# A change to a kernel

A Trainium2 kernel in raw Bass. Each change is traced through the code before it is run; then its result is given, and at the end why.

## The inputs

From the reference program:

~~~python
kernel_name = 'mk_decoder_postln_d1_seqx_r8_329ef3'
~~~

The reference program's inputs, by name, type and shape:

~~~text
x: float32 [4, 256, 256]
ctx_1024: float32 [4, 256, 128]
L0_attn_Wq: float32 [256, 256]
L0_attn_bq: float32 [256]
L0_attn_Wk: float32 [256, 256]
L0_attn_bk: float32 [256]
L0_attn_Wv: float32 [256, 256]
L0_attn_bv: float32 [256]
L0_attn_Wo: float32 [256, 256]
L0_attn_bo: float32 [256]
L0_attn_Wi: float32 [256, 1]
L0_attn_bi: float32 [1]
L0_xattn_in_proj_w: float32 [256, 128]
L0_xattn_conv_w: float32 [256, 4]
L0_xattn_conv_b: float32 [256]
L0_xattn_x_proj_w: float32 [40, 256]
L0_xattn_dt_proj_w: float32 [256, 8]
L0_xattn_dt_proj_b: float32 [256]
L0_xattn_A_log: float32 [256, 16]
L0_xattn_D: float32 [256]
L0_ffn_router_w: float32 [256, 8]
L0_ffn_router_b: float32 [8]
L0_ffn_expert_w: float32 [8, 256, 256]
L0_ffn_expert_b: float32 [8, 256]
L0_ffn_out_w: float32 [256, 256]
L0_ffn_out_b: float32 [256]
~~~

## The kernel

This version passes the check below. Parts that the changes do not touch are left out, as marked.

~~~python
from contextlib import ExitStack
import numpy as np
import concourse.bass as bass
from concourse import mybir
F32 = mybir.dt.float32
F32R = mybir.dt.float32r
BF16 = mybir.dt.bfloat16
ALU = mybir.AluOpType
ACT = mybir.ActivationFunctionType
AX = mybir.AxisListType
P = 128
B, S, H = 4, 256, 256
DC = 128
TOK = B * S
NT = TOK // P
HC = H // P
# ... lines 17 to 20 left out
SLOTS = 52
PAIRS = NH // 2
SC = 2 * SLOTS
NS, TAPS, DR = 16, 4, 8
E = 8
HALF = TOK // 2
HT = NT // 2
# ... lines 28 to 33 stand in the diff
    [0, P, 2 * P, 2, 1, HPC, SLOTS, 2 * S, 2, 2, E * E, P]).tolist()
def decoder_layer(nc, ctxT, pkA, dtpT, pkC, xT, x, wq, wk, wv, wo, rows, headones, sel, bo, ob, ew, rw, ow, eb, rb, out):
    with ExitStack() as ctx:
# ... lines 37 to 40 left out
        def sem(name):
            return ctx.enter_context(nc.semaphore(name))
        psS = psum("psS", [P, 4, 512])
        psB = psum("psB", [P, 512])
        psA = psum("psA", [P, 3, 512])
# ... lines 46 to 50 left out
        ew_in = [s_xT[:, q, :] for q in range(2)]
        s_eb = s_xT[BIAS:P, :, :].rearrange("p m t -> p (m t)")
        ge = s_xT[:, :, :].rearrange("p m (h t) -> p (m h) t", h=2)
        s_x = sb("s_x", [P, NT, H])
        xb, zt, x2b = s_x, s_x, s_x
        s_wq = sb("s_wq", [P, HC, H])
        s_ow = s_wq
# ... lines 58 to 60 left out
        cmb, y3 = s_wk, s_wv
        ho_eb = sb("ho_eb", [P, E * H], F32R)
        ho_r = ho_eb[0:NH, 0:NH * SLOTS].rearrange("p (m s) -> p m s", m=HC)
        eb_st = ho_eb[BIAS:P, :]
        s_sel = sb("s_sel", [P, 2 * NS, P], BF16)
        s_bo = sb("s_bo", [P, H])
        s_ob = sb("s_ob", [P, H])
        ew_hi = sb("ew_hi", [P, HC, E * H], F32R)
        ew_lo = sb("ew_lo", [P, HC, E * H], F32R)
        s_rw = sb("s_rw", [P, HC, E])
        rw_hi = sb("rw_hi", [P, HC, E], F32R)
        rw_lo = sb("rw_lo", [P, HC, E], F32R)
        s_rb = sb("s_rb", [P, E])[BIAS:P, :]
        rb_st = sb("rb_st", [P, E], F32R)[BIAS:P, :]
        ones2 = c[BIAS:P, C_ON2:C_ON2 + P]
        ones2r = sb("ones2r", [P, P], F32R)[BIAS:P, :]
        ident = c[:, C_ID:C_ID + P]
# ... lines 78 to 84 left out
        ysum, yg = xc[:, 0, :].rearrange("p (e l) -> p e l", e=2), xc[:, 1, :].rearrange("p (e l) -> p e l", e=2)
# ... lines 86 to 120 left out
        OT = sb("OT", [P, HC, P])
        x1 = sb("x1", [P, NT, H])
        x2, fin = x1, x1
        st = sb("st", [P, 6])
        mv1, mv2, mv3 = (sb(f"mv{i}", [P, NT, 2]) for i in (1, 2, 3))
        ve1, ve2, ve3 = (sb(f"ve{i}", [P, NT]) for i in (1, 2, 3))
        rs1, rs2, rs3 = (sb(f"rs{i}", [P, NT]) for i in (1, 2, 3))
        mhalf = sb("mhalf", [P, NT])
        x2h = sb("x2h", [P, HT, HC, P], F32R)
        x2l = sb("x2l", [P, HT, HC, P], F32R)
        lg = sb("lg", [P, HT, E])
        cmp1 = imp[:, 0:HT * E * E].rearrange("p (t i j) -> p t i j", t=HT, i=E)
        cmp2 = imp[:, 512:512 + HT * E * E].rearrange("p (t i j) -> p t i j", t=HT, i=E)
        rk8 = sb("rk8", [P, HT, E])
        lm = sb("lm", [P, HT])
        ls = sb("ls", [P, HT, E])
        le = sb("le", [P, HT, E])
# ... lines 138 to 140 left out
        cT = OT
        names = ["ctxT", "pkA", "dtpT", "pkC", "xT", "x", "wq", "wk", "wv", "wo", "rows", "ho", "sel", "bo", "ob",
                 "rw", "rb", "ow", "eb"]
        L = {n: sem("ld_" + n) for n in names}
# ... lines 145 to 147 left out
        aexp_ok, aneg_ok, diag_ok, prep_ok = (sem(n) for n in ("aexp_ok", "aneg_ok", "diag_ok", "prep_ok"))
        imp_mm, imp_ok, impc_mm, onehot_ok, qt_mm, qt_ok = (sem(n) for n in ("imp_mm", "imp_ok", "impc_mm", "onehot_ok", "qt_mm", "qt_ok"))
        xsel_mm, xs_ok, kt_mm, v_mm, bdk_ok, vbd_ok, ho_ok = (sem(n) for n in ("xsel_mm", "xs_ok", "kt_mm", "v_mm", "bdk_ok", "vbd_ok", "ho_ok"))
        score_mm, max_ok, mT_mm, mTn_ok, shift_mm, probs_ok, pT_mm, pT_ok, av_mm, on_ok, oT_mm, oT_ok, wo_mm = (
            sem(n) for n in ("score_mm", "max_ok", "mT_mm", "mTn_ok", "shift_mm", "probs_ok", "pT_mm", "pT_ok", "av_mm",
                             "on_ok", "oT_mm", "oT_ok", "wo_mm"))
        xb_ok, y1_ok, mv1_ok, rs1_ok, x1_ok, zt_ok, z_ok = (sem(n) for n in ("xb_ok", "y1_ok", "mv1_ok", "rs1_ok", "x1_ok", "zt_ok", "z_ok"))
        b_mm, bb_ok, c_mm, dA_ok, dBu_ok, scan_ok, prod_ok, psm_ok, sum_mm = (
            sem(n) for n in ("b_mm", "bb_ok", "c_mm", "dA_ok", "dBu_ok", "scan_ok", "prod_ok", "psm_ok", "sum_mm"))
        ysum_ok, yg_ok, yT_mm, y2_ok, rs2_ok, x2_ok, x2T_mm, x2h_ok, x2l_ok, x2b_ok = (
            sem(n) for n in ("ysum_ok", "yg_ok", "yT_mm", "y2_ok", "rs2_ok", "x2_ok", "x2T_mm", "x2h_ok", "x2l_ok", "x2b_ok"))
# ... lines 159 to 169 stand in the diff
        @block.sync
        def _(sp):
            for dst, src, n in ((a[:], pkA, "pkA"), (s_ctxT[:], ctxT, "ctxT"), (s_xT[:], xT, "xT"),
                                (s_dtpT[32:32 + DR, :], dtpT, "dtpT"), (s_x[:], x, "x"), (s_sel[:], sel, "sel"),
                                (s_wk[:], wk, "wk"), (s_wv[:], wv, "wv"), (s_wo[:], wo, "wo")):
                sp.dma_start(dst, src).then_inc(L[n], 16)
            sp.wait_ge(qt_mm, 4)
            sp.dma_start(s_ow[:], ow).then_inc(L["ow"], 16)
# ... lines 178 to 188 left out
        def _(pe):
# ... lines 190 to 221 left out
            def bcast_b(k, j):
                hb, n = k // NPAIR, 2 * (k % NPAIR) + j
                if 2 * k + j >= 1:
                    pe.wait_ge(bb_ok, 2 * k + j)
                pe.matmul(psB[:, :], s_sel[:, n, :], stack[:, hb * 512:(hb + 1) * 512],
                          start=True, stop=True).then_inc(b_mm, 1)
            def bcast_c(k):
                hb, p = k // NPAIR, k % NPAIR
                if k >= 1:
                    pe.wait_ge(prod_ok, 2 * k)
                for j in range(2):
                    mm = pe.matmul(psS[:, 2 + j, :], s_sel[:, NS + 2 * p + j, :], stack[:, hb * 512:(hb + 1) * 512],
                                   start=True, stop=True)
                mm.then_inc(c_mm, 1)
            def skip_sum(hb):
                for e in range(2):
                    if hb == 1:
                        pe.wait_ge(ysum_ok, e + 1)
                    pe.matmul(yps[e], diagD[:, e, :], u[:, e, hb * 512:(hb + 1) * 512], start=True, stop=False)
            def state_sum(k, e):
                pe.wait_ge(psm_ok, 2 * k + e + 1)
                pe.matmul(yps[e], ident, psm[:, e, :], start=False, stop=k % NPAIR == NPAIR - 1).then_inc(sum_mm, 1)
            def scores(un):
                b, t = un // 2, un
                if un >= 1:
                    pe.wait_ge(pT_ok, un)
                for m in range(HC):
                    mm = pe.matmul(psA[:, m, 0:HPC * SLOTS], QT[:, m, t * P:(t + 1) * P],
                                   bdK[:, m * B + b, :, :], start=True, stop=True)
# ... lines 251 to 258 stand in the diff
                for m in range(HC):
                    mm = pe.matmul(psA[:, m, 0:HPC * SLOTS], mTn[:, :], ho_r[:, m, :], start=False, stop=True,
                                   skip_group_check=True)
                mm.then_inc(shift_mm, 1)
            def probs_turn(un):
                pe.wait_ge(probs_ok, un + 1)
                for j in range(PAIRS):
                    mm = pe.transpose(psA[0:SC, j // 4, (j % 4) * P:(j % 4 + 1) * P], Pm[:, j, :], ident)
# ... lines 267 to 272 stand in the diff
                mm.then_inc(av_mm, 1)
            def out_turn(un):
                pe.wait_ge(on_ok, un + 1)
                for m in range(HC):
                    mm = pe.transpose(psA[:, 2, m * P:(m + 1) * P], On[:, m * P:(m + 1) * P], ident)
                mm.then_inc(oT_mm, 1)
            def out_proj(un):
                pe.wait_ge(oT_ok, un + 1)
                for m in range(HC):
                    mm = pe.matmul(psA[:, 2, 256:512], OT[:, m, :], s_wo[:, m, :], start=m == 0, stop=m == HC - 1)
                mm.then_inc(wo_mm, 1)
# ... lines 284 to 326 left out
            for m in range(HC):
                dst = psA[:, 2, m * B * SLOTS:(m + 1) * B * SLOTS]
# ... lines 329 to 333 left out
            for b in range(B):
                dst = psA[0:SC, b // 2, (b % 2) * H:(b % 2 + 1) * H]
# ... lines 336 to 340 left out
            pe.wait_ge(L["sel"], 16)
            pe.wait_ge(imp_ok, 2)
            bcast_b(0, 0)
            bcast_b(0, 1)
            pe.wait_ge(delta_ok, 2)
# ... lines 346 to 402 stand in the diff
                    for xx in (x2h, x2l):
                        for ww in (rw_hi, rw_lo):
# ... lines 405 to 458 stand in the diff
                                (s_bo[:], bo, "bo"), (s_rw[:], rw, "rw"), (s_rb, rb, "rb"), (s_ob[:], ob, "ob")):
                act.dma_start(dst, src).then_inc(L[n], 16)
            def exps(k, e):
                hb, p = k // NPAIR, k % NPAIR
# ... lines 463 to 470 left out
            def copy_b(k, j):
                act.wait_ge(b_mm, 2 * k + j + 1)
                if k >= 2:
                    act.wait_ge(dBu_ok, 2 * (k - 1))
                act.copy(Bb[:, k % 2, j * 512:(j + 1) * 512], psB[:, :]).then_inc(bb_ok, 1)
# ... lines 476 to 493 left out
            for n in range(2):
                act.wait_ge(xdbl_mm, n + 1)
                cols = slice(n * 512, (n + 1) * 512)
                act.copy(stack[:, cols], psS[:, n, :]).then_inc(part1_ok, 1)
                act.copy(dtl[32:32 + DR, cols], psS[32:32 + DR, n, :]).then_inc(dtl_ok, 1)
            for n in range(2):
                act.wait_ge(rest_ok, n + 1)
                cols = slice(n * 512, (n + 1) * 512)
# ... lines 502 to 514 left out
            for d in range(2):
                act.copy(xs[:, :, :, d, :], sel_in)
                act.copy(occ[:, :, d, :], psA[0:1, 0, 0:B * SLOTS].rearrange("p (b s) -> p b s", s=SLOTS)).then_inc(xs_ok, 1)
            copy_b(0, 0)
            copy_b(0, 1)
            act.wait_ge(delta_ok, 2)
# ... lines 521 to 605 stand in the diff
            def link(ins):
                steps[0] += 1
                ins.then_inc(dve_step, 1)
                dve.wait_ge(dve_step, steps[0])
# ... lines 610 to 678 left out
            def keys_values():
# ... lines 680 to 691 left out
                dve.tensor_copy(Vbd[:, :, :, HD:HD + 1],
                                c[0:SC, C_VD:C_VD + 2].unsqueeze(1).unsqueeze(3).to_broadcast([SC, B * PAIRS, 2, 1])
                                ).then_inc(vbd_ok, 1)
# ... lines 695 to 700 stand in the diff
                dve.wait_ge(c_mm, k + 1)
                dve.wait_ge(scan_ok, 2 * k + e + 1)
                dve.tensor_tensor(hs[:, e, :], hs[:, e, :], cps.rearrange("p n l -> p (n l)"), ALU.mult).then_inc(prod_ok, 1)
            def add_pair(k, e):
                dve.wait_ge(prod_ok, 2 * k + e + 1)
                if k >= 1:
                    dve.wait_ge(sum_mm, 2 * (k - 1) + e + 1)
                dve.tensor_tensor(psm[:, e, :], hs[:, e, 0:512], hs[:, e, 512:1024], ALU.add).then_inc(psm_ok, 1)
            def score_max(un):
                dve.wait_ge(score_mm, un + 1)
                if un >= 1:
                    dve.wait_ge(mT_mm, un)
                dve.tensor_reduce(mx[:, :].rearrange("p (m h) -> p m h", m=HC),
                                  psA[:, 0:2, 0:HPC * SLOTS].rearrange("p m (h s) -> p m h s", s=SLOTS), AX.X, ALU.max
                                  ).then_inc(max_ok, 1)
            def normalise(un):
# ... lines 717 to 722 stand in the diff
                                  rden[:, :].unsqueeze(2).to_broadcast([P, NH, HD]), ALU.mult).then_inc(on_ok, 1)
            def moments(y, mv, done):
                link(dve.bn_stats(st[:, :], y))
                dve.bn_aggr(mv, st[:, :]).then_inc(done, 1)
            def residual1(t):
                dve.wait_ge(wo_mm, t + 1)
                dve.wait_ge(xb_ok, t + 1)
                dve.tensor_tensor(x1[:, t, :], psA[:, 2, 256:512], xb[:, t, :], ALU.add).then_inc(y1_ok, 1)
                dve.wait_ge(y1_ok, t + 1)
                moments(x1[:, t, :], mv1[:, t, :], mv1_ok)
            def norm1(t):
                dve.wait_ge(rs1_ok, t + 1)
                dve.tensor_scalar(x1[:, t, :], x1[:, t, :], mv1[:, t, 0:1], rs1[:, t:t + 1], ALU.subtract,
                                  ALU.mult).then_inc(x1_ok, 1)
            def gate_z(t):
                dve.wait_ge(zt_ok, t + 1)
                dve.scalar_tensor_tensor(zt[:, t, :], zt[:, t, :], 1.0, x1[:, t, :], ALU.add, ALU.mult).then_inc(z_ok, 1)
            def gated(hb, e):
                dve.wait_ge(ysum_ok, 2 * hb + e + 1)
                dve.wait_ge(z_ok, 4 * (hb + 1))
                if hb == 1:
                    dve.wait_ge(yT_mm, HT)
                dve.scalar_tensor_tensor(yg[:, e, :].rearrange("p (b l) -> p b l", b=2),
# ... lines 746 to 778 stand in the diff
                dve.wait_ge(rs2_ok, t + 1)
# ... lines 780 to 792 stand in the diff
                tri8 = c[:, C_TR8:C_TR8 + E * E].rearrange("p (i j) -> p i j", i=E).unsqueeze(1).to_broadcast([P, HT, E, E])
                link(dve.tensor_reduce(lm[:, :], lg[:, :, :], AX.X, ALU.max))
                dve.tensor_tensor(ls[:, :, :], lg[:, :, :], lm[:, :].unsqueeze(2).to_broadcast([P, HT, E]),
                                  ALU.subtract).then_inc(ls_ok, 1)
                dve.tensor_tensor(cmp1, over, own, ALU.is_gt)
                link(dve.tensor_tensor(cmp2, over, own, ALU.is_equal))
# ... lines 799 to 813 stand in the diff
                for h in range(2):
                    x_ = 2 * q + h
                    g, src = gates[:, t, x_:x_ + 1], ge[:, i % 4, h * H:(h + 1) * H]
                    if x_ == 0:
                        link(dve.tensor_scalar(o, src, g, None, ALU.mult))
                    else:
                        ins = dve.scalar_tensor_tensor(o, src, g, o, ALU.mult, ALU.add)
                        if h == 0:
                            link(ins)
                ins.then_inc(mix_ok, 1)
                dve.wait_ge(mix_ok, i + 1)
# ... lines 825 to 859 stand in the diff
            def link(ins):
# ... lines 861 to 870 stand in the diff
            pool.memset(onescol[:, :], 1.0).then_inc(prep_ok, 1)
            pool.wait_ge(prep_ok, 1)
            pool.wait_ge(L["bo"], 16)
            for k in range(ITER):
                hb = k // NPAIR
                for e in range(2):
                    pool.wait_ge(du_ok, e + 1)
                    pool.wait_ge(bb_ok, 2 * k + 2)
                    if k >= 1:
                        pool.wait_ge(scan_ok, 2 * (k - 1) + e + 1)
                    pool.tensor_tensor(dBu[:, e, :].rearrange("p (j l) -> p j l", j=2),
# ... lines 882 to 914 stand in the diff
    tri = np.concatenate([(j[None, :] < (q * P + p)[:, None]) for q in range(2)], 1).astype(np.float32)
    mask8 = (p[:, None] // HD == np.arange(HPC)[None, :]).astype(np.float32)
    iota = np.broadcast_to(np.arange(SLOTS, dtype=np.float32), (P, SLOTS))
# ... lines 918 to 921 left out
    ones2 = np.zeros((P, P), np.float32)
# ... lines 923 to 930 left out
    return np.eye(P, dtype=np.float32), mask8, iota, tri, own, own * weight[:, None], tri8, ones2, headones.reshape(NH, HC, -1), sel
# ... lines 932 to 939 left out
    ident, mask8, iota, tri, own, weight, tri8, ones2, headones, sel = constants()
# ... lines 941 to 953 left out
    eb, rb = np.zeros((64, E * H), np.float32), np.zeros((64, E), np.float32)
    eb[0] = eb[32] = ff["expert_b"].reshape(-1)
    rb[0] = rb[32] = ff["router_b"]
# ... lines 957 to 962 left out
        ow=chunked(ff["out_w"]), eb=eb, rb=rb)
# ... lines 964 to 973 left out
~~~

## The check

Each version is built for the chip and then run in the instruction-level simulator with its race detector on. The run must end, and the outputs must be finite and agree with the reference within bounds. A version can fail by a data race, a semaphore race, a deadlock, NaN or inf, wrong values, a read of memory that it has not written, or a refusal by the build. The simulator fills memory that was never written with NaN and refuses most reads of bytes that still belong to an earlier tile. The race detector takes semaphore waits and drains, with what follows from them, as order. Queue order serves between TensorE's matmuls and transposes, except in the row-tile case below; on another engine it does not order a compute instruction's write after an earlier compute instruction's read, whatever the distance. It also counts as data races, when nothing orders them, two engines on one PSUM bank and 32-partition quadrant, reads included; two matmuls from different row tiles of one tiling mode into one bank and quadrant; and two Pool instructions in which different Q7 cores both read or both write the same 16 partitions, the cores being counted from each operand's start partition. A wait on an engine's compute instruction covers its earlier compute instructions. Most reads of SBUF or PSUM bytes last written under another tensor's name are refused, padding included.

## Change 1, to the kernel above

~~~diff
--- before.py
+++ after.py
@@ -28,6 +28,10 @@
 NPAIR = NS // 2
 ITER = 2 * NPAIR
 EPS = 1e-5
+MOE0 = NPAIR + 3
+PER_ITER = 2
+UNITS = HT * E // 2
+INLOOP = (ITER - MOE0) * PER_ITER
 BIAS = 64
 A_INP, A_CW, A_CB, A_XP, A_DTB, A_AL, A_D, A_END = np.cumsum([0, H, 2 * TAPS, 2, 2 * P, 2, 2 * NS, 2]).tolist()
 C_ID, C_WI, C_BQ, C_BI, C_M8, C_IOTA, C_TRI, C_VM, C_VD, C_TR8, C_ON2, C_END = np.cumsum(
@@ -159,11 +163,20 @@
         hi_ok, lo_ok, rt_mm, lg_ok, ls_ok, le_ok, gate_ok = (sem(n) for n in ("hi_ok", "lo_ok", "rt_mm", "lg_ok", "ls_ok", "le_ok", "gate_ok"))
         ex_mm, ge_ok, mix_ok, cT_mm, cT_ok, ow_mm, y3_ok, rs3_ok, fin_ok = (
             sem(n) for n in ("ex_mm", "ge_ok", "mix_ok", "cT_mm", "cT_ok", "ow_mm", "y3_ok", "rs3_ok", "fin_ok"))
-        mv2_ok, mv3_ok, ewh_ok, ewl_ok = (sem(n) for n in ("mv2_ok", "mv3_ok", "ewh_ok", "ewl_ok"))
+        mv2_ok, mv3_ok, ewh_ok, ewl_ok, ebh_ok, ebl_ok, top_ok = (
+            sem(n) for n in ("mv2_ok", "mv3_ok", "ewh_ok", "ewl_ok", "ebh_ok", "ebl_ok", "top_ok"))
         ew_ld = [sem(f"ld_ew{q}") for q in range(4)]
         dve_step, pool_step, stored = sem("dve_step"), sem("pool_step"), sem("stored")
         X4 = [psS[:, 2 * e:2 * e + 2, :].rearrange("p n (b l) -> p (n b) l", b=2) for e in range(2)]
         yps = [psS[:, e, :] for e in range(2)]
+        def turned(t):
+            return (psA if t < HT else psS)[:, (t % HT) // 2, (t % 2) * H:(t % 2 + 1) * H]
+        def pair_end(t):
+            return t - t % 2 + 2
+        def logits(hb):
+            return psA[:, 2, 0:HT * E] if hb == 0 else psS[:, 2, 0:HT * E]
+        def expert_bank(i):
+            return psA[:, i % 2, :] if i < UNITS else (psS[:, 3, :], psA[:, 0, :], psA[:, 1, :], psS[:, 2, :])[i % 4]
         cps = psS[:, 2:4, :]
         out_t = out.rearrange("b (t p) h -> (b t) p h", p=P)
         block = ctx.enter_context(nc.Block())
@@ -251,8 +264,8 @@
                 mm.then_inc(score_mm, 1)
             def max_turn(un):
                 pe.wait_ge(max_ok, un + 1)
-                if un >= 1:
-                    pe.wait_ge(y1_ok, un)
+                if un >= 2:
+                    pe.wait_ge(oT_ok, un - 1)
                 pe.transpose(psA[0:NH, 2, 0:P], mx[:, :], ident).then_inc(mT_mm, 1)
             def shift(un):
                 pe.wait_ge(mTn_ok, un + 1)
@@ -267,6 +280,9 @@
                 mm.then_inc(pT_mm, 1)
             def mix_values(un):
                 pe.wait_ge(pT_ok, un + 1)
+                if un >= 1:
+                    pe.wait_ge(oT_ok, un)
+                    pe.wait_ge(y1_ok, un)
                 for j in range(PAIRS):
                     mm = pe.matmul(psA[:, 2, P + 34 * j:P + 34 * (j + 1)], PT[:, j, :],
                                    Vbd[:, (un // 2) * PAIRS + j, :, :], start=True, stop=True)
@@ -346,57 +362,37 @@
             bcast_c(0)
             pe.wait_ge(diag_ok, 1)
             skip_sum(0)
-            pe.wait_ge(bdk_ok, 1)
-            pe.wait_ge(vbd_ok, 1)
-            pe.wait_ge(ho_ok, 1)
-            pe.wait_ge(L["wo"], 16)
-            for k in range(ITER):
-                un, last = k // 2, k == ITER - 1
-                if k % 2 == 0:
-                    scores(un)
-                    if not last:
-                        bcast_b(k + 1, 0)
-                    max_turn(un)
-                    shift(un)
-                    state_sum(k, 0)
-                    bcast_b(k + 1, 1)
-                    probs_turn(un)
-                    bcast_c(k + 1)
-                    state_sum(k, 1)
-                    mix_values(un)
+            bcast_b(1, 0)
+            bcast_b(1, 1)
+            def y_turns(hb):
+                pe.wait_ge(yg_ok, 2 * (hb + 1))
+                if hb == 0:
+                    pe.wait_ge(pT_ok, NT)
                 else:
-                    if not last:
-                        bcast_b(k + 1, 0)
-                    out_turn(un)
-                    state_sum(k, 0)
-                    out_proj(un)
-                    if not last:
-                        bcast_b(k + 1, 1)
-                        bcast_c(k + 1)
-                    state_sum(k, 1)
-                    if k == NPAIR - 1:
-                        skip_sum(1)
-            def y_turn(t):
-                b, q = t // 2, t % 2
-                pe.wait_ge(yg_ok, 4 if b >= 2 else 2)
-                if t >= 2:
-                    pe.wait_ge(y2_ok, t - 1)
-                for e in range(2):
-                    mm = pe.transpose(psA[:, t % 2, e * P:(e + 1) * P], yg[:, e, (b % 2) * S + q * P:(b % 2) * S + (q + 1) * P], ident)
-                mm.then_inc(yT_mm, 1)
+                    pe.wait_ge(ysum_ok, 4)
+                for t in range(hb * HT, (hb + 1) * HT):
+                    b, q = t // 2, t % 2
+                    for e in range(2):
+                        mm = pe.transpose(turned(t)[:, e * P:(e + 1) * P],
+                                          yg[:, e, (b % 2) * S + q * P:(b % 2) * S + (q + 1) * P], ident)
+                    mm.then_inc(yT_mm, 1)
             def x2_turn(t):
                 pe.wait_ge(x2_ok, t + 1)
-                if t >= 1:
-                    pe.wait_ge(x2l_ok, t)
-                if t % HT == 0:
-                    pe.wait_ge(y2_ok, t + HT)
+                pe.wait_ge(y2_ok, pair_end(t))
                 for m in range(HC):
-                    mm = pe.transpose(psA[:, 0, m * P:(m + 1) * P], x2[:, t, m * P:(m + 1) * P], ident)
+                    mm = pe.transpose(turned(t)[:, m * P:(m + 1) * P], x2[:, t, m * P:(m + 1) * P], ident)
                 mm.then_inc(x2T_mm, 1)
             def router(t):
+                hb = t // HT
+                if t == 0:
+                    pe.wait_ge(hi_ok, 1)
+                    pe.wait_ge(lo_ok, 1)
+                    pe.wait_ge(y1_ok, NT)
+                if t == HT:
+                    pe.wait_ge(prod_ok, 2 * ITER)
                 pe.wait_ge(x2h_ok, t + 1)
                 pe.wait_ge(x2l_ok, t + 1)
-                dst = psA[:, 1, (t % HT) * E:(t % HT + 1) * E]
+                dst = logits(hb)[:, (t % HT) * E:(t % HT + 1) * E]
                 pe.matmul(dst, ones2r[:, :], rb_st[:, :], start=True, stop=False)
                 i = 0
                 for m in range(HC):
@@ -405,54 +401,120 @@
                             i += 1
                             mm = pe.matmul(dst, xx[:, t % HT, m, :], ww[:, m, :], start=False, stop=i == 4 * HC)
                 mm.then_inc(rt_mm, 1)
-            def experts(t):
-                for q in range(E // 2):
-                    i = t * (E // 2) + q
-                    if i >= 4:
-                        pe.wait_ge(ge_ok, i - 3)
-                    cols = slice(q * 512, (q + 1) * 512)
-                    dst = psS[:, i % 4, :]
-                    pe.matmul(dst, ones2r[:, :], eb_st[:, cols], start=True, stop=False)
-                    for m in range(HC):
-                        pe.matmul(dst, x2h[:, t % HT, m, :], ew_hi[:, m, cols], start=False, stop=False)
-                        pe.matmul(dst, x2h[:, t % HT, m, :], ew_lo[:, m, cols], start=False, stop=False)
-                        mm = pe.matmul(dst, x2l[:, t % HT, m, :], ew_hi[:, m, cols], start=False, stop=m == HC - 1)
-                    mm.then_inc(ex_mm, 1)
-            def mixed_out(t):
+            def expert_pair(i):
+                t, q = i // (E // 2), i % (E // 2)
+                if i == 0:
+                    pe.wait_ge(ebl_ok, 2)
+                    pe.wait_ge(x2l_ok, HT)
+                elif 2 <= i < UNITS:
+                    pe.wait_ge(ge_ok, i - 1)
+                elif UNITS <= i < UNITS + 4:
+                    pe.wait_ge(ge_ok, UNITS)
+                    pe.wait_ge(lg_ok, 2)
+                elif i >= UNITS + 4:
+                    pe.wait_ge(ge_ok, i - 3)
+                cols = slice(q * 512, (q + 1) * 512)
+                dst = expert_bank(i)
+                pe.matmul(dst, ones2r[:, :], eb_st[:, cols], start=True, stop=False)
+                for m in range(HC):
+                    pe.matmul(dst, x2h[:, t % HT, m, :], ew_hi[:, m, cols], start=False, stop=False)
+                    pe.matmul(dst, x2h[:, t % HT, m, :], ew_lo[:, m, cols], start=False, stop=False)
+                    mm = pe.matmul(dst, x2l[:, t % HT, m, :], ew_hi[:, m, cols], start=False, stop=m == HC - 1)
+                mm.then_inc(ex_mm, 1)
+            def mixed_turn(t):
                 pe.wait_ge(mix_ok, (E // 2) * (t + 1))
+                if t == 0:
+                    pe.wait_ge(lg_ok, 1)
                 if t >= 1:
-                    pe.wait_ge(cT_ok, t)
+                    pe.wait_ge(y3_ok, t)
                 for m in range(HC):
-                    mm = pe.transpose(psB[:, m * P:(m + 1) * P], cmb[:, t % 2, m * P:(m + 1) * P], ident)
+                    mm = pe.transpose(psA[:, 2, m * P:(m + 1) * P], cmb[:, t % 2, m * P:(m + 1) * P], ident)
                 mm.then_inc(cT_mm, 1)
+            def mixed_proj(t):
+                if t == 0:
+                    pe.wait_ge(L["ow"], 16)
                 pe.wait_ge(cT_ok, t + 1)
                 if t >= 1:
                     pe.wait_ge(y3_ok, t)
                 for m in range(HC):
-                    mm = pe.matmul(psA[:, 2, 0:H], cT[:, m, :], s_ow[:, m, :], start=m == 0, stop=m == HC - 1)
+                    mm = pe.matmul(psA[:, 2, H:2 * H], cT[:, m, :], s_ow[:, m, :], start=m == 0, stop=m == HC - 1)
                 mm.then_inc(ow_mm, 1)
-            for hb in range(2):
-                tiles = range(hb * HT, (hb + 1) * HT)
-                if hb == 0:
-                    pe.wait_ge(y1_ok, NT)
-                else:
-                    pe.wait_ge(lg_ok, 1)
-                for t in tiles:
-                    y_turn(t)
-                if hb == 0:
-                    pe.wait_ge(hi_ok, 1)
-                    pe.wait_ge(lo_ok, 1)
-                    pe.wait_ge(ysum_ok, 4)
-                    pe.wait_ge(prod_ok, 2 * ITER)
-                    pe.wait_ge(L["ow"], 16)
-                for t in tiles:
-                    x2_turn(t)
-                    router(t)
-                for t in tiles:
-                    experts(t)
-                    if t % HT >= 1:
-                        mixed_out(t - 1)
-                mixed_out(tiles[-1])
+            pe.wait_ge(bdk_ok, 1)
+            pe.wait_ge(vbd_ok, 1)
+            pe.wait_ge(ho_ok, 1)
+            for k in range(ITER):
+                if k < NT:
+                    scores(k)
+                if 1 <= k <= NT:
+                    mix_values(k - 1)
+                if k >= 1:
+                    state_sum(k - 1, 0)
+                if k < NT:
+                    max_turn(k)
+                if k >= 1:
+                    state_sum(k - 1, 1)
+                if k + 2 < ITER:
+                    bcast_b(k + 2, 0)
+                if k < NT:
+                    shift(k)
+                if k >= MOE0:
+                    expert_pair(PER_ITER * (k - MOE0))
+                if k == NPAIR + 2:
+                    for t in range(HT):
+                        x2_turn(t)
+                if k + 2 < ITER:
+                    bcast_b(k + 2, 1)
+                if 1 <= k <= NT:
+                    out_turn(k - 1)
+                if k == NPAIR:
+                    skip_sum(1)
+                if k == NPAIR + 1:
+                    y_turns(0)
+                if k < NT:
+                    probs_turn(k)
+                if k == 1:
+                    pe.wait_ge(L["wo"], 16)
+                if k == MOE0 + 3:
+                    mixed_turn(0)
+                if k >= MOE0:
+                    expert_pair(PER_ITER * (k - MOE0) + 1)
+                if k + 1 < ITER:
+                    bcast_c(k + 1)
+                if 1 <= k <= NT:
+                    out_proj(k - 1)
+                if k == MOE0 + 3:
+                    mixed_proj(0)
+                if k == NPAIR + 2:
+                    for t in range(HT):
+                        router(t)
+            state_sum(ITER - 1, 0)
+            state_sum(ITER - 1, 1)
+            expert_pair(10)
+            expert_pair(11)
+            mixed_turn(1)
+            y_turns(1)
+            expert_pair(12)
+            mixed_proj(1)
+            expert_pair(13)
+            x2_turn(4)
+            x2_turn(5)
+            expert_pair(14)
+            expert_pair(15)
+            mixed_turn(2)
+            x2_turn(6)
+            x2_turn(7)
+            mixed_proj(2)
+            for t in range(HT, NT):
+                router(t)
+            for t in range(HT, NT):
+                for q in range(E // 2):
+                    expert_pair(t * (E // 2) + q)
+                    if q == 1:
+                        mixed_turn(t - 1)
+                    if q == 2:
+                        mixed_proj(t - 1)
+            mixed_turn(NT - 1)
+            mixed_proj(NT - 1)
         @block.scalar
         def _(act):
             for dst, src, n in ((c[:], pkC, "pkC"), (s_wq[:], wq, "wq"), (s_rows, rows, "rows"), (s_ho, headones, "ho"),
@@ -521,85 +583,119 @@
             exps(0, 1)
             act.wait_ge(L["ho"], 16)
             act.copy(ho_r[:, :, :], s_ho[:, :, :]).then_inc(ho_ok, 1)
+            copy_b(1, 0)
+            copy_b(1, 1)
+            def weight_high(q):
+                act.wait_ge(ew_ld[q], 16)
+                act.copy(ew_hi[:, q // 2, (q % 2) * TOK:(q % 2 + 1) * TOK], ew_in[q % 2]).then_inc(ewh_ok, 1)
+            def bias_high(q):
+                if q == 0:
+                    act.wait_ge(L["eb"], 16)
+                act.copy(eb_st[:, q * TOK:(q + 1) * TOK], s_eb[:, q * TOK:(q + 1) * TOK]).then_inc(ebh_ok, 1)
+            def router_high():
+                act.wait_ge(L["rw"], 16)
+                act.wait_ge(L["rb"], 16)
+                act.copy(rw_hi[:, :, :], s_rw[:, :, :])
+                act.copy(ones2r[:, :], ones2[:, :])
+                act.copy(rb_st[:, :], s_rb[:, :]).then_inc(hi_ok, 1)
+            def copy_sums(hb):
+                for e in range(2):
+                    act.wait_ge(sum_mm, 2 * (NPAIR * (hb + 1) - 1) + e + 1)
+                    if hb == 1:
+                        act.wait_ge(yg_ok, e + 1)
+                    act.copy(ysum[:, e, :], yps[e]).then_inc(ysum_ok, 1)
+            def gate_tanh(t):
+                act.wait_ge(x1_ok, t + 1)
+                act.activation(zt[:, t, :], x1[:, t, :], ACT.Tanh, scale=0.5).then_inc(zt_ok, 1)
+            def x2_high(t):
+                act.wait_ge(x2T_mm, pair_end(t))
+                if t >= HT:
+                    act.wait_ge(ex_mm, (E // 2) * (t - HT + 1))
+                act.copy(x2h[:, t % HT, :, :].rearrange("p m t -> p (m t)"), turned(t)).then_inc(x2h_ok, 1)
+            def gate_exp(hb):
+                act.wait_ge(ls_ok, hb + 1)
+                act.activation(le[:, :, :], ls[:, :, :], ACT.Exp).then_inc(le_ok, 1)
+            def gelu(i):
+                act.wait_ge(ex_mm, i + 1)
+                if i >= 4:
+                    act.wait_ge(mix_ok, i - 3)
+                act.activation(ge[:, i % 4, :], expert_bank(i), ACT.Gelu_apprx_tanh).then_inc(ge_ok, 1)
+            def copy_mixed(t):
+                act.wait_ge(cT_mm, t + 1)
+                if t >= 1:
+                    act.wait_ge(ow_mm, t)
+                act.copy(cT[:, :, :].rearrange("p m t -> p (m t)"), psA[:, 2, 0:H]).then_inc(cT_ok, 1)
             for k in range(ITER):
-                un, more = k // 2, k < ITER - 1
-                if more:
+                if k + 1 < ITER:
                     exps(k + 1, 0)
-                if 4 <= k < 8:
-                    q = k - 4
-                    act.wait_ge(ew_ld[q], 16)
-                    act.copy(ew_hi[:, q // 2, (q % 2) * TOK:(q % 2 + 1) * TOK], ew_in[q % 2]).then_inc(ewh_ok, 1)
-                if k % 2 == 0:
-                    if more:
-                        copy_b(k + 1, 0)
-                    act.wait_ge(mT_mm, un + 1)
+                    exps(k + 1, 1)
+                if k < NT:
+                    act.wait_ge(mT_mm, k + 1)
+                    if k >= 1:
+                        act.wait_ge(shift_mm, k)
                     act.mul(mTn[:, :], psA[0:NH, 2, 0:P], -1.0).then_inc(mTn_ok, 1)
-                    if more:
-                        copy_b(k + 1, 1)
-                    act.wait_ge(shift_mm, un + 1)
-                    if un >= 1:
-                        act.wait_ge(pT_mm, un)
+                if k == NPAIR:
+                    copy_sums(0)
+                if k + 2 < ITER:
+                    copy_b(k + 2, 0)
+                if k == MOE0:
+                    gate_exp(0)
+                if k == NPAIR + 2:
+                    for t in range(HT):
+                        x2_high(t)
+                if k < NT:
+                    act.wait_ge(shift_mm, k + 1)
+                    if k >= 1:
+                        act.wait_ge(pT_mm, k)
                     act.activation(Pm[:, :, :].rearrange("p (m j) s -> p m (j s)", m=HC), psA[:, 0:2, 0:HPC * SLOTS],
                                    ACT.Exp, scale=float(HD) ** -0.5).then_inc(probs_ok, 1)
-                    if more:
-                        exps(k + 1, 1)
-                    act.wait_ge(pT_mm, un + 1)
-                    if un >= 1:
-                        act.wait_ge(av_mm, un)
+                if k + 2 < ITER:
+                    copy_b(k + 2, 1)
+                if 1 <= k <= NT:
+                    act.wait_ge(oT_mm, k)
+                    if k >= 2:
+                        act.wait_ge(wo_mm, k - 1)
+                    act.copy(OT[:, :, :].rearrange("p m t -> p (m t)"), psA[:, 2, 0:256]).then_inc(oT_ok, 1)
+                if k < NT:
+                    act.wait_ge(pT_mm, k + 1)
+                    if k >= 1:
+                        act.wait_ge(av_mm, k)
                     act.copy(PT[:, :, :].rearrange("p (m j) s -> p m (j s)", m=2), psA[0:SC, 0:2, :]).then_inc(pT_ok, 1)
-                else:
-                    if more:
-                        copy_b(k + 1, 0)
-                    act.wait_ge(oT_mm, un + 1)
-                    if un >= 1:
-                        act.wait_ge(wo_mm, un)
-                    act.copy(OT[:, :, :].rearrange("p m t -> p (m t)"), psA[:, 2, 0:256]).then_inc(oT_ok, 1)
-                    if more:
-                        copy_b(k + 1, 1)
-                        exps(k + 1, 1)
-                    if k % NPAIR == NPAIR - 1:
-                        for e in range(2):
-                            act.wait_ge(sum_mm, 2 * k + e + 1)
-                            if k > NPAIR:
-                                act.wait_ge(yg_ok, e + 1)
-                            act.copy(ysum[:, e, :], yps[e]).then_inc(ysum_ok, 1)
-                    if un >= 1:
-                        act.wait_ge(x1_ok, un)
-                        act.activation(zt[:, un - 1, :], x1[:, un - 1, :], ACT.Tanh, scale=0.5).then_inc(zt_ok, 1)
-            act.wait_ge(x1_ok, NT)
-            act.activation(zt[:, NT - 1, :], x1[:, NT - 1, :], ACT.Tanh, scale=0.5).then_inc(zt_ok, 1)
-            act.wait_ge(L["rw"], 16)
-            act.wait_ge(L["rb"], 16)
-            act.wait_ge(prep_ok, 1)
-            act.wait_ge(L["eb"], 16)
-            act.copy(rw_hi[:, :, :], s_rw[:, :, :])
-            act.copy(ones2r[:, :], ones2[:, :])
-            act.copy(rb_st[:, :], s_rb[:, :])
-            act.copy(eb_st[:, :], s_eb).then_inc(hi_ok, 1)
-            for hb in range(2):
-                tiles = range(hb * HT, (hb + 1) * HT)
-                for t in tiles:
-                    act.wait_ge(x2T_mm, t + 1)
-                    if hb == 1:
-                        act.wait_ge(ex_mm, (E // 2) * HT)
-                    act.copy(x2h[:, t % HT, :, :].rearrange("p m t -> p (m t)"), psA[:, 0, 0:256]).then_inc(x2h_ok, 1)
-                act.wait_ge(ls_ok, hb + 1)
-                act.activation(le[:, :, :], ls[:, :, :], ACT.Exp).then_inc(le_ok, 1)
-                def copy_mixed(t):
-                    act.wait_ge(cT_mm, t + 1)
-                    if t >= 1:
-                        act.wait_ge(ow_mm, t)
-                    act.copy(cT[:, :, :].rearrange("p m t -> p (m t)"), psB[:, 0:256]).then_inc(cT_ok, 1)
-                for t in tiles:
-                    for q in range(E // 2):
-                        i = t * (E // 2) + q
-                        act.wait_ge(ex_mm, i + 1)
-                        if i >= 4:
-                            act.wait_ge(mix_ok, i - 3)
-                        act.activation(ge[:, i % 4, :], psS[:, i % 4, :], ACT.Gelu_apprx_tanh).then_inc(ge_ok, 1)
-                        if t % HT >= 1 and q == 1:
-                            copy_mixed(t - 1)
-                copy_mixed(tiles[-1])
+                if 2 <= k < NT + 2:
+                    gate_tanh(k - 2)
+                if 1 <= k < 5:
+                    weight_high(k - 1)
+                if k == 6:
+                    router_high()
+                if 7 <= k < 9:
+                    bias_high(k - 7)
+                if k == MOE0 + 3:
+                    copy_mixed(0)
+                if k == MOE0:
+                    act.wait_ge(ebl_ok, 2)
+                if k >= MOE0:
+                    for j in range(PER_ITER):
+                        gelu(PER_ITER * (k - MOE0) + j)
+            copy_sums(1)
+            gelu(10)
+            gelu(11)
+            copy_mixed(1)
+            gelu(12)
+            gelu(13)
+            x2_high(4)
+            x2_high(5)
+            gelu(14)
+            gelu(15)
+            copy_mixed(2)
+            x2_high(6)
+            x2_high(7)
+            gate_exp(1)
+            for t in range(HT, NT):
+                for q in range(E // 2):
+                    gelu(t * (E // 2) + q)
+                    if q == 2:
+                        copy_mixed(t - 1)
+            copy_mixed(NT - 1)
         @block.vector
         def _(dve):
             steps = [0]
@@ -695,6 +791,8 @@
             def scan(k, e):
                 dve.wait_ge(dA_ok, 2 * k + e + 1)
                 dve.wait_ge(dBu_ok, 2 * k + e + 1)
+                if k >= 1:
+                    dve.wait_ge(psm_ok, 2 * (k - 1) + e + 1)
                 dve.tensor_tensor_scan(hs[:, e, :], dA[:, e, :, :, :].rearrange("p j b l -> p (j b l)"), dBu[:, e, :],
                                        0.0, ALU.mult, ALU.add).then_inc(scan_ok, 1)
             def times_c(k, e):
@@ -717,6 +815,8 @@
                 dve.wait_ge(av_mm, un + 1)
                 if un >= 1:
                     dve.wait_ge(oT_mm, un)
+                if un + 1 < NT:
+                    dve.wait_ge(mTn_ok, un + 2)
                 o = psA[:, 2, P:P + NH * (HD + 1)].rearrange("p (h d) -> p h d", d=HD + 1)
                 link(dve.reciprocal(rden[:, :].unsqueeze(2), o[:, :, HD:HD + 1]))
                 dve.tensor_tensor(On[:, :].rearrange("p (h d) -> p h d", d=HD), o[:, :, 0:HD],
@@ -746,33 +846,9 @@
                                          ysum[:, e, :].rearrange("p (b l) -> p b l", b=2), 0.5,
                                          zt[:, :, :].rearrange("p (b e) l -> p b e l", e=2)[:, 2 * hb:2 * hb + 2, e, :],
                                          ALU.mult, ALU.mult).then_inc(yg_ok, 1)
-            keys_values()
-            for k in range(ITER):
-                un = k // 2
-                scan(k, 0)
-                times_c(k, 0)
-                if k % 2 == 0:
-                    score_max(un)
-                else:
-                    normalise(un)
-                add_pair(k, 0)
-                scan(k, 1)
-                times_c(k, 1)
-                add_pair(k, 1)
-                if k % 2 == 0 and un >= 1:
-                    norm1(un - 1)
-                if k % 2 == 1:
-                    residual1(un)
-                    if un >= 1:
-                        gate_z(un - 1)
-                if k == NPAIR + 2:
-                    gated(0, 0)
-                    gated(0, 1)
-            norm1(NT - 1)
-            gate_z(NT - 1)
             def residual2(t):
-                dve.wait_ge(yT_mm, t + 1)
-                dve.tensor_tensor(x2[:, t, :], psA[:, t % 2, 0:H], x1[:, t, :], ALU.add).then_inc(y2_ok, 1)
+                dve.wait_ge(yT_mm, pair_end(t))
+                dve.tensor_tensor(x2[:, t, :], turned(t), x1[:, t, :], ALU.add).then_inc(y2_ok, 1)
                 dve.wait_ge(y2_ok, t + 1)
                 moments(x2[:, t, :], mv2[:, t, :], mv2_ok)
             def norm2(t):
@@ -780,13 +856,13 @@
                 dve.tensor_scalar(x2[:, t, :], x2[:, t, :], mv2[:, t, 0:1], rs2[:, t:t + 1], ALU.subtract,
                                   ALU.mult).then_inc(x2_ok, 1)
             def x2_low(t):
-                dve.wait_ge(x2h_ok, t + 1)
-                dve.tensor_tensor(x2l[:, t % HT, :, :].rearrange("p m t -> p (m t)"), psA[:, 0, 0:256],
+                dve.wait_ge(x2h_ok, pair_end(t))
+                dve.tensor_tensor(x2l[:, t % HT, :, :].rearrange("p m t -> p (m t)"), turned(t),
                                   x2h[:, t % HT, :, :].rearrange("p m t -> p (m t)").bitcast(F32), ALU.subtract
                                   ).then_inc(x2l_ok, 1)
-            def gating(hb):
+            def gate_ranks(hb):
                 dve.wait_ge(rt_mm, HT * (hb + 1))
-                dve.tensor_copy(lg[:, :, :].rearrange("p t e -> p (t e)"), psA[:, 1, 0:HT * E]).then_inc(lg_ok, 1)
+                dve.tensor_copy(lg[:, :, :].rearrange("p t e -> p (t e)"), logits(hb)).then_inc(lg_ok, 1)
                 dve.wait_ge(lg_ok, hb + 1)
                 over = lg[:, :, :].unsqueeze(2).to_broadcast([P, HT, E, E])
                 own = lg[:, :, :].unsqueeze(3).to_broadcast([P, HT, E, E])
@@ -799,15 +875,18 @@
                 link(dve.tensor_tensor(cmp2, cmp2, tri8, ALU.mult))
                 link(dve.tensor_tensor(cmp1, cmp1, cmp2, ALU.add))
                 link(dve.tensor_reduce(rk8[:, :, :], cmp1, AX.X, ALU.add))
-                link(dve.tensor_scalar(rk8[:, :, :], rk8[:, :, :], 2.0, None, ALU.is_lt))
+                dve.tensor_scalar(rk8[:, :, :], rk8[:, :, :], 2.0, None, ALU.is_lt).then_inc(top_ok, 1)
+            def gate_weights(hb):
                 dve.wait_ge(le_ok, hb + 1)
+                dve.wait_ge(top_ok, hb + 1)
                 link(dve.tensor_tensor(le[:, :, :], le[:, :, :], rk8[:, :, :], ALU.mult))
                 link(dve.tensor_reduce(gs[:, :], le[:, :, :], AX.X, ALU.add))
                 link(dve.reciprocal(gr[:, :], gs[:, :]))
                 link(dve.tensor_tensor(gates[:, hb * HT:(hb + 1) * HT, :], le[:, :, :],
                                        gr[:, :].unsqueeze(2).to_broadcast([P, HT, E]), ALU.mult))
-            def mix(t, q):
-                i, o = t * (E // 2) + q, cmb[:, t % 2, :]
+            def mix(i):
+                t, q = i // (E // 2), i % (E // 2)
+                o = cmb[:, t % 2, :]
                 if q == 0 and t >= 2:
                     dve.wait_ge(cT_mm, t - 1)
                 dve.wait_ge(ge_ok, i + 1)
@@ -825,35 +904,86 @@
             def residual3(t):
                 dve.wait_ge(ow_mm, t + 1)
                 dve.wait_ge(x2b_ok, t // HT + 1)
-                dve.tensor_tensor(y3[:, t % 2, :], psA[:, 2, 0:H], x2b[:, t, :], ALU.add).then_inc(y3_ok, 1)
+                dve.tensor_tensor(y3[:, t % 2, :], psA[:, 2, H:2 * H], x2b[:, t, :], ALU.add).then_inc(y3_ok, 1)
                 dve.wait_ge(y3_ok, t + 1)
                 moments(y3[:, t % 2, :], mv3[:, t, :], mv3_ok)
             def norm3(t):
                 dve.wait_ge(rs3_ok, t + 1)
                 dve.tensor_scalar(fin[:, t, :], y3[:, t % 2, :], mv3[:, t, 0:1], rs3[:, t:t + 1], ALU.subtract,
                                   ALU.mult).then_inc(fin_ok, 1)
-            for hb in range(2):
-                tiles = range(hb * HT, (hb + 1) * HT)
-                if hb == 1:
-                    gated(1, 0)
-                    gated(1, 1)
-                for t in tiles:
-                    residual2(t)
-                    if t % HT >= 1:
-                        norm2(t - 1)
-                norm2(tiles[-1])
-                for t in tiles:
-                    x2_low(t)
-                gating(hb)
-                for t in tiles:
-                    for q in range(E // 2):
-                        mix(t, q)
-                        if q == 2 and t % HT >= 1:
-                            residual3(t - 1)
-                    if t % HT >= 1:
-                        norm3(t - 1)
-                residual3(tiles[-1])
-                norm3(tiles[-1])
+            keys_values()
+            for k in range(ITER):
+                scan(k, 0)
+                scan(k, 1)
+                if k < NT:
+                    score_max(k)
+                if k == NPAIR + 2:
+                    for t in range(HT):
+                        norm2(t)
+                if k == MOE0:
+                    gate_ranks(0)
+                if k > MOE0:
+                    mix(PER_ITER * (k - MOE0 - 1))
+                times_c(k, 0)
+                if 1 <= k <= NT:
+                    normalise(k - 1)
+                times_c(k, 1)
+                if 2 <= k < NT + 2:
+                    norm1(k - 2)
+                if 3 <= k < NT + 3:
+                    gate_z(k - 3)
+                if k > MOE0:
+                    mix(PER_ITER * (k - MOE0 - 1) + 1)
+                add_pair(k, 0)
+                add_pair(k, 1)
+                if 1 <= k <= NT:
+                    residual1(k - 1)
+                if k == NPAIR:
+                    gated(0, 0)
+                    gated(0, 1)
+                if k == NPAIR + 1:
+                    for t in range(HT):
+                        residual2(t)
+                if k == NPAIR + 2:
+                    for t in range(HT):
+                        x2_low(t)
+                if k == MOE0:
+                    gate_weights(0)
+                if k == MOE0 + 4:
+                    residual3(0)
+            mix(8)
+            mix(9)
+            norm3(0)
+            gated(1, 0)
+            gated(1, 1)
+            mix(10)
+            mix(11)
+            for t in range(HT, NT):
+                residual2(t)
+            residual3(1)
+            mix(12)
+            for t in range(HT, NT):
+                norm2(t)
+            mix(13)
+            norm3(1)
+            x2_low(4)
+            x2_low(5)
+            mix(14)
+            mix(15)
+            x2_low(6)
+            x2_low(7)
+            residual3(2)
+            gate_ranks(1)
+            norm3(2)
+            gate_weights(1)
+            for t in range(HT, NT):
+                for q in range(E // 2):
+                    mix(t * (E // 2) + q)
+                    if q == 2:
+                        residual3(t - 1)
+                norm3(t - 1)
+            residual3(NT - 1)
+            norm3(NT - 1)
         @block.gpsimd
         def _(pool):
             steps = [0]
@@ -861,10 +991,15 @@
                 steps[0] += 1
                 ins.then_inc(pool_step, 1)
                 pool.wait_ge(pool_step, steps[0])
-            def rstd(mv, ve, rs, t, done, ready):
-                pool.wait_ge(ready, t + 1)
-                link(pool.tensor_scalar(ve[:, t:t + 1], mv[:, t, 1:2], EPS, 1.0, ALU.add, ALU.mult))
-                pool.tensor_tensor(rs[:, t:t + 1], ve[:, t:t + 1], mhalf[:, t:t + 1], ALU.pow).then_inc(done, 1)
+            def rstd(mv, ve, rs, t, done, ready, n=1):
+                pool.wait_ge(ready, t + n)
+                link(pool.tensor_scalar(ve[:, t:t + n], mv[:, t:t + n, 1], EPS, 1.0, ALU.add, ALU.mult))
+                pool.tensor_tensor(rs[:, t:t + n], ve[:, t:t + n], mhalf[:, t:t + n], ALU.pow).then_inc(done, n)
+            def add_bias(hb):
+                pool.wait_ge(x2_ok, HT * (hb + 1))
+                pool.wait_ge(L["ob"], 16)
+                pool.tensor_tensor(x2b[:, hb * HT:(hb + 1) * HT, :], x2[:, hb * HT:(hb + 1) * HT, :],
+                                   s_ob[:, :].unsqueeze(1).to_broadcast([P, HT, H]), ALU.add).then_inc(x2b_ok, 1)
             for e in range(2):
                 pool.memset(dA[:, e, :, :, 0:1], 0.0)
             pool.memset(mhalf[:, :], -0.5)
@@ -882,33 +1017,42 @@
                                        Bb[:, k % 2, :].rearrange("p (j l) -> p j l", j=2),
                                        du[:, e, hb * 512:(hb + 1) * 512].unsqueeze(1).to_broadcast([P, 2, 512]),
                                        ALU.mult).then_inc(dBu_ok, 1)
-                if k % 2 == 0 and k >= 2:
-                    rstd(mv1, ve1, rs1, k // 2 - 1, rs1_ok, mv1_ok)
-                if 4 <= k < 8:
-                    q = k - 4
+                if k < NT:
+                    pool.wait_ge(xsel_mm, 1)
+                    pool.tensor_tensor(xb[:, k, :], s_x[:, k, :], s_bo[:, :], ALU.add).then_inc(xb_ok, 1)
+                if 2 <= k < NT + 2:
+                    rstd(mv1, ve1, rs1, k - 2, rs1_ok, mv1_ok)
+                if 3 <= k < 7:
+                    q = k - 3
                     pool.wait_ge(ewh_ok, q + 1)
                     part = slice((q % 2) * TOK, (q % 2 + 1) * TOK)
                     pool.tensor_tensor(ew_lo[:, q // 2, part], ew_in[q % 2], ew_hi[:, q // 2, part].bitcast(F32),
                                        ALU.subtract).then_inc(ewl_ok, 1)
-                if k % 2 == 0:
-                    pool.wait_ge(xsel_mm, 1)
-                    pool.tensor_tensor(xb[:, k // 2, :], s_x[:, k // 2, :], s_bo[:, :], ALU.add).then_inc(xb_ok, 1)
-            rstd(mv1, ve1, rs1, NT - 1, rs1_ok, mv1_ok)
-            pool.wait_ge(hi_ok, 1)
-            link(pool.tensor_tensor(rw_lo[:, :, :], s_rw[:, :, :], rw_hi[:, :, :].bitcast(F32), ALU.subtract))
-            link(pool.tensor_tensor(rb_st[32:33, :], s_rb[32:33, :], rb_st[32:33, :].bitcast(F32), ALU.subtract))
-            pool.tensor_tensor(eb_st[32:33, :], s_eb[32:33, :], eb_st[32:33, :].bitcast(F32), ALU.subtract).then_inc(lo_ok, 1)
-            pool.wait_ge(lo_ok, 1)
-            for hb in range(2):
-                tiles = range(hb * HT, (hb + 1) * HT)
-                for t in tiles:
-                    rstd(mv2, ve2, rs2, t, rs2_ok, mv2_ok)
-                pool.wait_ge(x2_ok, HT * (hb + 1))
-                pool.wait_ge(L["ob"], 16)
-                pool.tensor_tensor(x2b[:, tiles[0]:tiles[-1] + 1, :], x2[:, tiles[0]:tiles[-1] + 1, :],
-                                   s_ob[:, :].unsqueeze(1).to_broadcast([P, HT, H]), ALU.add).then_inc(x2b_ok, 1)
-                for t in tiles:
-                    rstd(mv3, ve3, rs3, t, rs3_ok, mv3_ok)
+                if k == NPAIR:
+                    pool.wait_ge(hi_ok, 1)
+                    link(pool.tensor_tensor(rw_lo[:, :, :], s_rw[:, :, :], rw_hi[:, :, :].bitcast(F32), ALU.subtract))
+                    pool.tensor_tensor(rb_st[32:33, :], s_rb[32:33, :], rb_st[32:33, :].bitcast(F32), ALU.subtract).then_inc(lo_ok, 1)
+                    pool.wait_ge(lo_ok, 1)
+                if k in (NPAIR + 1, NPAIR + 3):
+                    q = (k - NPAIR) // 2
+                    pool.wait_ge(ebh_ok, q + 1)
+                    pool.wait_ge(dBu_ok, 2 * k + 2)
+                    pool.wait_ge(rs1_ok, NT)
+                    part = slice(q * TOK, (q + 1) * TOK)
+                    pool.tensor_tensor(eb_st[32:33, part], s_eb[32:33, part], eb_st[32:33, part].bitcast(F32),
+                                       ALU.subtract).then_inc(ebl_ok, 1)
+                    pool.wait_ge(ebl_ok, q + 1)
+                if k == NPAIR + 2:
+                    rstd(mv2, ve2, rs2, 0, rs2_ok, mv2_ok, HT)
+                if k == MOE0 + 1:
+                    add_bias(0)
+            rstd(mv3, ve3, rs3, 0, rs3_ok, mv3_ok)
+            rstd(mv2, ve2, rs2, HT, rs2_ok, mv2_ok, HT)
+            rstd(mv3, ve3, rs3, 1, rs3_ok, mv3_ok)
+            rstd(mv3, ve3, rs3, 2, rs3_ok, mv3_ok)
+            add_bias(1)
+            for t in range(3, NT):
+                rstd(mv3, ve3, rs3, t, rs3_ok, mv3_ok)
 def constants():
     p = np.arange(P)
     j = np.arange(S)
~~~

### Trace

1. Hunks. Constants: NT=8, HT=4, NPAIR=8, ITER=16.
- New constants: MOE0=11, UNITS=16, INLOOP=10.
- New semaphores ebh_ok, ebl_ok, top_ok. `turned(t)`: psA (t<4) or psS, banks 0/1, two tiles a bank. `logits`: psA bank 2 or psS bank 2. `expert_bank`: psA 0/1 for i<16.
- `max_turn` waits oT_ok≥un-1 instead of y1_ok.
- `mix_values` gains oT_ok≥un, y1_ok≥un.
- PE schedule: one attention unit per k; cT moves from psB to psA bank 2; experts start at k=11.
- ACT schedule rewritten; `act.wait_ge(prep_ok, 1)` dropped; eb copy split.
- `scan` gains a psm_ok wait; `normalise` gains mTn_ok≥un+2.
- DVE schedule rewritten; gating split in two.
- Pool: batched `rstd`, `add_bias`, moved low parts.

2. Orders per trip k.
PE: scores(k), mix_values(k-1), state_sum(k-1,0), max_turn(k), state_sum(k-1,1), bcast_b(k+2,0), shift(k), bcast_b(k+2,1), out_turn(k-1), probs_turn(k), bcast_c(k+1), out_proj(k-1).
ACT: exps(k+1), mTn(k), copy_b(k+2,0), Exp(k), copy_b(k+2,1), OT(k-1), PT(k), gate_tanh(k-2).
DVE: scans(k), score_max(k), times_c(k,0), normalise(k-1), times_c(k,1), norm1(k-2), gate_z(k-3), add_pairs(k), residual1(k-1).

3. psA bank 2 in attention, k=2. Does `max_turn(2)` write the bank while DVE `residual1(0)` reads columns 256:512? `mix_values(1)` precedes it on PE and waits y1_ok≥1. Closed. Against `normalise(1)`: it waits mTn_ok≥3, which follows mT_mm≥3, so both the transpose and the ACT read are finished. `out_turn(1)` waits on_ok≥2. OT copy waits oT_mm≥2; `out_proj(1)` waits oT_ok≥2; `residual1(1)` waits wo_mm≥2. At k=8 `normalise(7)` has no mTn wait, and mTn(7) finished before shift(7). The bank is passed along a chain.

4. A cycle there? `mix_values(1)` at PE k=2 needs y1_ok≥1: residual1(0) at DVE k=1, after times_c(1,·) (c_mm≥2, PE k=0) and add_pair(1,·) (sum_mm≥2, PE k=1), needing wo_mm≥1 from out_proj(0), last at PE k=1. None depends on PE k=2. normalise(1) needs mTn(2), needing max_turn(2), needing score_max(2), earlier on DVE. bcast_c(k+1) needs prod_ok≥2k+2, after normalise(k-1), whose needs precede it on PE. No cycle.

5. Bb slot. copy_b(k+2,·) waits dBu_ok≥2(k+1); Pool dBu(k,1) needs scan(k-1,1) and bb_ok≥2k+2. Both come from earlier trips. The waits in `exps` are left out.

6. k=8: `gated(0,e)` waits ysum_ok≥e+1 and `z_ok ≥ 4*(hb+1)` = 4. gate_z(k-3) runs at k=3..6 for t=0..3, so z_ok=4 by k=6. copy_sums(0) at ACT k=8 waits sum_mm≥15,16, from state_sum(7,·) at PE k=8. Those need psm_ok 16 from DVE k=7. `skip_sum(1)` at PE k=8 waits ysum_ok, precedes state_sum(8,·) at k=9. Order holds.

7. k=9: `y_turns(0)` writes psA banks 0,1 after pT_ok≥8 and yg_ok≥2. residual2(t) waits yT_mm≥pair_end(t): t=0,1 wait 2 (bank 0 complete while PE writes bank 1). It writes `x2[:, t]`=x1, last read by gate_z on DVE and by tanh; gated waited z_ok≥4, which covers both. `st` is shared: bn_stats of residual2(0) after bn_aggr of residual1(7) at k=8. Write after read on DVE; is it ordered? DVE k=9 add_pair waits sum_mm, times_c waits scan_ok≥19, a wait on a later DVE instruction, covering earlier ones. Between residual2(0) and (1): bn_aggr(0) reads st, then `dve.wait_ge(y2_ok, 2)` on the later add covers it. Closed.

8. k=10: Pool rstd(mv2,0,n=4) waits mv2_ok≥4 and adds 4 to rs2_ok. norm2(t) waits rs2_ok≥1..4, all met by one increment from 0 to 4; no other increment is in flight, since the second needs mv2_ok≥8. A wait value of 1 lies inside one jump of one increment, so only that increment can meet it. Deadlock check: norm2 sits at DVE k=10 after scan(10,1); Pool's rstd is after dBu(10,1), which needs scan(9,1). Free. x2_turn(t) waits y2_ok≥pair_end. x2_high waits x2T_mm≥pair_end; x2_low waits x2h_ok≥pair_end, so ACT and DVE never share a bank. x2_turn(2) writes bank 1 while ACT reads bank 0.

9. router(0..3) write psA bank 2 after y1_ok≥8. Each group starts and ends before the next, in queue order. router needs x2l_ok from the end of DVE k=10, after times_c(10) (c_mm≥11, PE k=9) and add_pair(10) (sum_mm≥20, PE k=10 start). Free. lo_ok comes at Pool k=8.

10. k=11: expert_pair(0) waits ebl_ok≥2 from Pool k=11, after dBu(11,1), needing scan(10,1), bb_ok≥24 (ACT k=9). `q=(k-8)//2`: k=9→0, k=11→1. Free. `eb_st = ho_eb[BIAS:P]` and ho_r lie in partitions 64+ and 0:NH. ge aliases s_xT, holding s_eb and ew_in; gelu(0) follows `act.wait_ge(ebl_ok, 2)`, and Pool's earlier ew_lo reads are covered by that wait. The eb load into s_xT[64:128] must follow the last ew_in reads (Pool k=6, ewl_ok=4), and bias_high(0) at ACT k=7 needs it; those DMA lines are left out. The ew loads needed at ACT k=1..4: q=2 reuses ew_in[0], needing ewl_ok≥1 from Pool k=3. ACT needs ew_ld[2] at the end of k=3; Pool k=3 needs bb_ok≥8 (ACT k=1), ewh_ok≥1, mv1_ok≥2 (DVE k=2). No cycle on the printed lines. ew_lo is complete before ebl_ok.

11. ge slots. gelu(i) waits mix_ok≥i-3; mix(i) runs a trip later: gelu(4) at k=13 needs mix(0) at k=12. gate_exp(0) at ACT k=11 needs ls_ok from gate_ranks(0), after scan(11,1), needing exps(11) at ACT k=10. cmp1/cmp2 alias `imp`, long dead. `link(le*rk8)` follows top_ok. Closed.

12. mixed_turn(0) at k=14 waits mix_ok≥4 (DVE k=13) and lg_ok≥1. copy_mixed(0) at ACT k=14 writes OT; last reader out_proj(7) precedes cT_mm. mixed_proj(0) waits cT_ok. residual3(0) at k=15 waits x2b_ok≥1. add_bias(0) at Pool k=12 writes x2b=s_x tiles 0..3, read as zt by gated(0); x2_ok≥4 follows it on DVE. Closed.

13. norm3(0) writes fin=x1 tile 0, read by add_bias (x2b_ok seen) and x2_turn (covered via ow_mm). Closed.

14. Tail. y_turns(1) writes psS banks 0,1 after ysum_ok≥4. gated(1) waits yT_mm≥4, z_ok≥8. DVE: mix(10), mix(11) come after gated(1); PE mixed_turn(1) needs mix_ok≥8 and y3_ok≥1. Free. expert_pair(12) needs ge_ok≥11; gelu(12) needs mix_ok≥9. x2_turn(4) needs norm2(4), after residual3(1) (ow_mm≥2, earlier on PE; x2b_ok≥1) and mix(12) (gelu(12), after copy_mixed(1)). Pool order: rstd3(0), rstd2(4), rstd3(1). Free.

15. x2h reuse: x2_high(4) waits ex_mm≥4, (6) ≥12, (7) ≥16. x2_low(t) follows x2h_ok, covering x2l readers. mixed_turn(2) needs mix(11), y3_ok≥2. cmb: mix(12) waits cT_mm≥2. y3 slot 0: residual3(2) after norm3(0), covered by later self-waits.

16. router(4) writes psS bank 2 after prod_ok≥32. expert 16 (psS 3), 17, 18 (psA 0,1), 19 (psS 2) wait ge_ok≥16, lg_ok≥2. gate_ranks(1) follows residual3(2) (x2b_ok≥1). le rewrite by gate_exp(1) follows ls_ok=2. residual3(4) needs add_bias(1), after rstd3(2). add_bias(1) overwrites zt tiles 4..7 after x2_ok≥8. mixed_turn(3) needs y3_ok≥3 and mix(15). Last trip: mixed_turn(7) waits y3_ok≥7, residual3(6) at t=7, q=2, needing mixed_proj(6), issued earlier.

17. Pool neighbours: xb add, then rstd and ew_lo use all 128 partitions from 0. The eb_st[32:33] operand starts at partition 96; it waits dBu_ok≥2k+2 and rs1_ok≥8, and ebl_ok after. At k=8, the rw_lo link covers earlier Pool work before rb_st. `st` in residual3(1) after residual2(7): y3_ok wait covers it.

18. No fault is found on the printed lines. The riskiest new accesses are the shared psA bank 2, closed by `dve.wait_ge(mTn_ok, un + 2)` and the waits in `mix_values`, and the ge/s_eb alias, closed by `act.wait_ge(ebl_ok, 2)`. The omitted DMA and `exps` waits stay unverified. The version is expected to pass.

Verdict before the run: it passes the check (chance of passing: 62 in 100).

### Result

The version passed the check.

## Why change 1 passed

A near version failed with a data race:

~~~text
PsumBankConflict: PSUM bank conflict (core 0): Activation READ(psA) and the earlier DVE READ(psA) both use PSUM bank 7, partitions 0-31, and nothing orders them: the earlier instruction is DVE instruction #72 and engine Activation is only synchronized with DVE instructions through #70.
Prior Instruction I-1814 : DVE Reciprocal wait:S[mT_mm]>=2 out=[dt.float32@rden_set:[[16, 128], [1, 16]]] in=[dt.float32@psA_set+1168:[[1536, 128], [17, 16]]]  update:S[dve_step]++1
[cut]
~~~

From that version to this one (the hunks that bear on the fault; 7 others are left out):

~~~diff
--- before.py
+++ after.py
@@ -814,5 +817,5 @@
                     dve.wait_ge(oT_mm, un)
                 if un + 1 < NT:
-                    dve.wait_ge(mT_mm, un + 2)
+                    dve.wait_ge(mTn_ok, un + 2)
                 o = psA[:, 2, P:P + NH * (HD + 1)].rearrange("p (h d) -> p h d", d=HD + 1)
                 link(dve.reciprocal(rden[:, :].unsqueeze(2), o[:, :, HD:HD + 1]))
~~~

The weakest place is `psA[:, 2]`, bank 7 in the message. Unit `un + 1` now starts before unit `un` is normalised, so ScalarE's `act.mul(mTn[:, :], psA[0:NH, 2, 0:P], -1.0)` and VectorE's reads in `normalise` fall in the same trip.

The rule comes from the check as stated, and the Trainium skill's "PSUM — Partial Sum Buffer" agrees: two engines on one bank and 32-partition quadrant collide, reads and disjoint columns included.

`dve.wait_ge(mTn_ok, un + 2)` holds the reciprocal until that ScalarE read has completed.

The near version waited on `mT_mm` instead. I-1814 shows `wait:S[mT_mm]>=2`, so `un` is 0. Its offset 1168 is 2·512 + 128 + 16, column 144 of `psA[:, 2]`. `mT_mm` covers only TensorE's transpose. The Activation instruction is cut from the message. It is likely the `act.mul` of k=1, which `mT_mm` ≥ 2 releases too, and whose partitions `0:NH` lie in 0-31. Nothing orders the two reads.

In the kernel before the change, `max_turn` waited `y1_ok` ≥ `un`, which VectorE raises after `normalise(un - 1)`, so the next `act.mul` came later. The pass is the simulator's; the chip was not run.

The trace in hindsight. Step 3 decided it: `normalise(1)` waits `mTn_ok` ≥ 3, so both the transpose and ScalarE's read of the bank have finished. Step 18 named that line, the one whose other form gave the near version's conflict.

Steps 5 and 10 rested on left-out lines: the waits in `exps`, and the `ew` and `eb` loads into `s_xT`. Step 11's "`imp`, long dead" was a guess, since the earlier uses of `imp` are not printed. The pass settles these three doubts for the simulator's check: no race, deadlock or stale read arose from them.

To carry over. When a reschedule overlaps two units that share a PSUM bank, list every engine that touches the bank in a trip, readers included. Where two engines read one bank and 32-partition quadrant, a reader must be ordered after the other reader's completion, as here by a wait on its semaphore, because a shared wait on the TensorE writer releases both at once.
